# A change to a kernel

A Trainium2 kernel in raw Bass. Each change is traced through the code before it is run; then its result is given, and at the end why.

## The inputs

From the reference program:

~~~python
kernel_name = 'mk_xattn_ffn_d2_seqx_r8_758b27'
~~~

The reference program's inputs, by name, type and shape:

~~~text
x: float32 [32, 64, 512]
ctx_4096: float32 [32, 64, 512]
L0_ffn_lora_A: float32 [8, 16, 512]
L0_ffn_lora_B: float32 [8, 512, 16]
L0_ffn_W: float32 [512, 512]
L0_ffn_bias: float32 [512]
L0_ffn_lora_weights: float32 [8]
L1_xattn_Wq: float32 [512, 512]
L1_xattn_bq: float32 [512]
L1_xattn_Wk: float32 [512, 128]
L1_xattn_bk: float32 [128]
L1_xattn_Wv: float32 [512, 128]
L1_xattn_bv: float32 [128]
L1_xattn_Wo: float32 [512, 512]
L1_xattn_bo: float32 [512]
L1_ffn_gate_w: float32 [512, 8]
L1_ffn_up_w: float32 [512, 1024]
L1_ffn_down_w: float32 [1024, 512]
L1_ffn_fc1_w: float32 [512, 256]
L1_ffn_fc2_w: float32 [256, 512]
L1_ffn_expert_w: float32 [256, 256]
L1_ffn_ln_gamma: float32 [512]
L1_ffn_ln_beta: float32 [512]
~~~

## The kernel

This version passes the check below. Parts that the changes do not touch are left out, as marked.

~~~python
from contextlib import ExitStack
import concourse.bass as bass
import numpy as np
from concourse import mybir
ALU = mybir.AluOpType
ACT = mybir.ActivationFunctionType
AX = mybir.AxisListType
F32 = mybir.dt.float32
F32R = mybir.dt.float32r
BF16 = mybir.dt.bfloat16
P = 128
BATCHES, SEQ, D = 32, 64, 512
TOKENS = BATCHES * SEQ
NT = TOKENS // P
DC = D // P
TOP = 8
ADAPT, RANK = 8, 16
LORA_SCALE = 32 / RANK
NKV, GROUPS, HD = 8, 4, 16
KVW = NKV * HD
PAIRS = NKV // 2
INNER, LAT, EXPERTS = 1024, 256, 8
IC = INNER // P
EPS = 1e-5
REMOVED = -3.0e38
REMOVED_BELOW = -1.0e38
Q0, K0, V0, W0, DFT = 0, P, 3 * P, 7 * P, 9 * P
ICORR0, IOUT0, SEL0, FIRST = 0, 256, 384, 896
IDENT0, HEAD0, ONES0, HALF0, EPS0, SMALL = 896, 1024, 1032, 1064, 1065, 1066
def transform(n, inputs, swapped):
    h = n // 2
    m = np.zeros((inputs, n))
    s = np.arange(inputs)
    for f in range(h + 1):
        m[:, f] = np.cos(2 * np.pi * ((f * s) % n) / n)
    for f in range(1, h):
        m[:, h + f] = -np.sin(2 * np.pi * ((f * s) % n) / n)
    return np.roll(m, h, axis=1) if swapped else m
# ... lines 39 to 52 left out
def constants():
    dft = np.zeros((P, DFT))
    ends = lambda m: np.concatenate([m[:SEQ - 1], m[SEQ - 1:].sum(0, keepdims=True)])
    small = np.zeros((P, SMALL))
# ... lines 57 to 65 left out
        small[:, IOUT0 + SEQ * j:IOUT0 + SEQ * (j + 1)] = inverse(2 * SEQ, SEQ, j, -1)
    small[:, IDENT0:IDENT0 + P] = np.eye(P)
    small[:, HEAD0:HEAD0 + NKV] = np.repeat(np.eye(NKV), HD, axis=0)
    small[:, ONES0:ONES0 + 2 * HD] = np.kron(np.eye(2), np.ones((SEQ, HD)))
    for p in range(PAIRS):
        for h in range(2):
            small[2 * p + h, SEL0 + P * p + SEQ * h:SEL0 + P * p + SEQ * (h + 1)] = 1.0
    small[:, HALF0], small[:, EPS0] = -0.5, EPS
    return dft.astype(np.float32), small.astype(np.float32)
def wait(eng, sem, value):
    if not (isinstance(value, int) and value <= 0):
        eng.wait_ge(sem, value)
def build(nc, x, ctx_in, lora_a, lora_b, w0, b0, lora_w, wq, bq, wk, bk, wv, bv, wo, bo,
# ... lines 79 to 82 left out
    x2_rows = nc.dram_tensor("x2_rows", [TOKENS, D], F32, kind="Internal").ap()
    with ExitStack() as ctx:
        def sb(name, shape, dt=F32, stack=ctx):
            return stack.enter_context(nc.sbuf_tensor(name, shape, dt))
        def sem(name):
            return ctx.enter_context(nc.semaphore(name))
        bank = [ctx.enter_context(nc.psum_tensor(f"bank{i}", [P, 512], F32)) for i in range(6)]
        wide = ctx.enter_context(nc.psum_tensor("wide", [P, 1024], F32))
        bank += [wide[:, 0:512], wide[:, 512:1024]]
        small = sb("small", [P, SMALL - FIRST])
        selb = sb("selb", [NKV, PAIRS * P], BF16)
        ident = small[:, IDENT0 - FIRST:IDENT0 - FIRST + P]
        head_of = small[:, HEAD0 - FIRST:HEAD0 - FIRST + NKV]
        ones_bd = small[:, ONES0 - FIRST:ONES0 - FIRST + 2 * HD]
        half, eps = (small[:, c - FIRST:c - FIRST + 1] for c in (HALF0, EPS0))
        bq_all = sb("bq_all", [P, D])
        bkv_all = sb("bkv_all", [P, 2 * KVW])
        bo_all = sb("bo_all", [P, D])
        gamma_all = sb("gamma_all", [P, D])
        beta_all = sb("beta_all", [P, D])
# ... lines 103 to 123 left out
        xn1, qf, x2 = sb("xn1", [P, D]), sb("qf", [P, D]), sb("x2", [P, D])
# ... lines 125 to 133 left out
        first = one("first", [P, FIRST])
# ... lines 135 to 151 left out
        bn2, mv2, va2, rs2 = one("bn2", [P, 6]), one("mv2", [P, 2]), one("va2", [P, 1]), one("rs2", [P, 1])
        pass1.close()
        down_h, down_l = sb("down_h", [P, IC * D], F32R), sb("down_l", [P, IC * D], F32R)
        qt_h, qt_l = sb("qt_h", [P, D], F32R), sb("qt_l", [P, D], F32R)
        qt_b = sb("qt_b", [P, D], BF16)
        kt_h, kt_l = sb("kt_h", [P, P], F32R), sb("kt_l", [P, P], F32R)
        kbd_h, kbd_l = sb("kbd_h", [P, 2, D], F32R), sb("kbd_l", [P, 2, D], F32R)
        kbd_b = sb("kbd_b", [P, 2, D], BF16)
        gmax = sb("gmax", [P, GROUPS * NKV])
        ngm = sb("ngm", [NKV, GROUPS * P], BF16)
        probs = sb("probs", [P, 2, PAIRS, GROUPS * SEQ])
        vbd = sb("vbd", [P, 2, PAIRS, 2, HD])
        y = sb("y", [P, GROUPS, 2, SEQ])
        y_h, y_l = sb("y_h", [P, D], F32R), sb("y_l", [P, D], F32R)
        x2_res, x3, x3b, x3c, xn4 = (sb(n, [P, D]) for n in ("x2_res", "x3", "x3b", "x3c", "xn4"))
        t4_h, t4_l = sb("t4_h", [P, D], F32R), sb("t4_l", [P, D], F32R)
        logits, lg, rw = sb("logits", [P, EXPERTS]), sb("lg", [P, TOP]), sb("rw", [P, 1])
        stage2 = sb("stage2", [P, INNER + 2 * D])
        act2, routed, z = stage2[:, 0:INNER], stage2[:, INNER:INNER + D], stage2[:, INNER + D:]
        ht_h, ht_l = sb("ht_h", [P, D], F32R), sb("ht_l", [P, D], F32R)
        bn4, mv4, va4, rs4 = (sb(n, [P, w]) for n, w in (("bn4", 6), ("mv4", 2), ("va4", 1), ("rs4", 1)))
        bn5, mv5, va5, rs5 = (sb(n, [P, w]) for n, w in (("bn5", 6), ("mv5", 2), ("va5", 1), ("rs5", 1)))
        SEMS = """stage2_in stage2_hi stage2_lo vbd_zero
            tile_loaded ctx2_loaded res2_loaded out_stored
            bn3_s mv3_s va3_s rs3_s xn3_s bn4_s mv4_s va4_s rs4_s xn4_s bn5_s mv5_s va5_s rs5_s zn_s
            ct_ps ct_hi ct_lo kv_ps kv_s qx_ps qx_hi qx_lo qy_ps q_s
            qkt_ps kt_hi kt_lo qt_hi qt_lo qt_bs kbd_s vbd_s g_ps gmax_s gmt_ps ngm_s s_ps probs_s
            pv_ps den_s y_s y_hi y_lo wo_ps x2b_s x3_s x3b_s x3c_s
            t4_ps t4_hi t4_lo u_ps relu_s h_s gate_ps lg_s top_s rw_s rt_out_ps routed_s
            ht_ps ht_hi ht_lo dn_ps z_s zg_s o_s
            const_in dft_loaded first_in merge_in lora_in bcast_in stage_in dft_hi dft_lo sel_ready gate_split
            bt_ps coef_ready bt_ready ext_ps ext_ready ef_ps ef_ready w0_ps w0_hi w0_lo rt_ps rt_hi rt_lo
            fct_ps fct_ready stage_hi stage_lo
            x_loaded ctx_loaded res_loaded bn1_s mv1_s va1_s rs1_s xn1_s x_hi x_lo c_hi c_lo
            q_ps qf_s k_ps prod_s v_ps vf_s corr_ps tops_s rep_s shift_s exp_s mask_s sum_s inv_s wgt_s
            wt_ps wt_hi wt_lo wf_ps prod2_s o_ps x1_s bn2_s mv2_s va2_s rs2_s xn2_s x1b_s
            xt_ps xt_hi xt_lo ffn_ps x2_s x2_stored""".split()
        S = {name: sem(name) for name in SEMS}
        block = ctx.enter_context(nc.Block())
        def rows(dram, t):
            return dram[bass.ts(t, P), :]
        LEAD, PEELED = 3, 4
        def pass1_loop(eng, body, peeled=lambda i: None):
            for i in range(-LEAD, PEELED):
                body(i)
                peeled(i)
            with eng.Fori(PEELED, NT - LEAD - 1) as i:
                body(i)
            for i in range(NT - LEAD - 1, NT + 1):
                body(i)
                peeled(i)
        W_BANK, V_BANK = (3, 0), (1, 2, 3, 0)
        def live(t):
            return not isinstance(t, int) or 0 <= t < NT
        def min_tiles(n, t):
            return n * (min(t, NT) if isinstance(t, int) else t)
        LEAD2 = 4
        EARLY = NT - 2
        def early(i, later=0):
            return isinstance(i, int) and i == EARLY + later
        def turned_bank(t, bank_of_ctx):
            first_tile = isinstance(t, int) and t == 0
            return bank[(1 if first_tile else 7) if bank_of_ctx else (4 if first_tile else 5)]
        def down_staged(i):
            return isinstance(i, int) and i < 3 - LEAD2
        def pass2_loop(eng, body, peeled=lambda i: None):
            for i in range(1 - LEAD2, 2):
                body(i)
                peeled(i)
            with eng.Fori(2, NT - LEAD2) as i:
                body(i)
            for i in range(NT - LEAD2, NT + 1):
                body(i)
# ... lines 225 to 231 left out
        WEIGHTS = {
# ... lines 233 to 239 left out
        STAGED = {i: n + 1 for n, i in enumerate(WEIGHTS)}
        LANDED = {i: 16 * sum(len(w[0]) for k, w in WEIGHTS.items() if k <= i) for i in WEIGHTS}
        def staged_before(i):
            return isinstance(i, int) and i - 1 in WEIGHTS
        @block.sync
        def _(sp):
            sp.dma_start(small[:], small_in[:, FIRST:SMALL]).then_inc(S["const_in"], 16)
            sp.dma_start(x_in[:], rows(x_rows, 0)).then_inc(S["x_loaded"], 16)
            sp.dma_start(stage[0][:, 0:DFT], dft_in).then_inc(S["dft_loaded"], 16)
            sp.dma_start(ctx_t[:], rows(ctx_rows, 0)).then_inc(S["ctx_loaded"], 16)
            sp.dma_start(first[:], small_in[:, 0:FIRST]).then_inc(S["first_in"], 16)
            def load2(t):
                if live(t):
                    if isinstance(t, int) and t < 2:
                        sp.wait_ge(S["x2_stored"], 16 * (t + 1))
                        sp.wait_ge(S["xn1_s"], NT)
                        sp.wait_ge(S["c_lo"], NT)
                    wait(sp, S["qx_ps"], t)
                    sp.dma_start(xn3[:], rows(x2_rows, t)).then_inc(S["tile_loaded"], 16)
                    wait(sp, S["ct_ps"], t)
                    sp.dma_start(ctx2[:], rows(ctx_rows, t)).then_inc(S["ctx2_loaded"], 16)
            def body(i):
# ... lines 262 to 268 left out
                if live(t):
                    sp.wait_ge(S["x2_s"], t + 1)
                    sp.dma_start(rows(x2_rows, t), x2[:]).then_inc(S["x2_stored"], 16)
                if early(i, 1):
                    load2(1)
# ... lines 274 to 281 left out
            def peeled(i):
                if i == -3:
                    sp.dma_start(w0_raw[:], w0.rearrange("(c p) d -> p c d", p=P)).then_inc(S["lora_in"], 16)
                    sp.dma_start(a_raw[:], lora_a.rearrange("n r d -> (n r) d")).then_inc(S["lora_in"], 16)
                    for c in range(DC):
                        sp.dma_start(b_raw[:, c, :].rearrange("p (n r) -> p n r", n=ADAPT),
                                     lora_b[:, c * P:(c + 1) * P, :].rearrange("n o r -> o n r")
                                     ).then_inc(S["lora_in"], 16)
                    for n in range(ADAPT):
                        sp.dma_start(coef[n * RANK:(n + 1) * RANK, :],
                                     lora_w[n:n + 1].rearrange("(a b) -> a b", a=1).to_broadcast([RANK, 1])
                                     ).then_inc(S["lora_in"], 16)
                    sp.dma_start(b0_all[:], b0.rearrange("(a n) -> a n", a=1).to_broadcast([P, D])
                                 ).then_inc(S["bcast_in"], 16)
                if i == -2:
                    sp.dma_start(ex_raw[:], expert_w.rearrange("(c p) n -> p c n", p=P)).then_inc(S["merge_in"], 16)
                    sp.dma_start(fc2_raw[:], fc2_w.rearrange("(c p) n -> p c n", p=P)).then_inc(S["merge_in"], 16)
                    sp.dma_start(fc1_raw[:], fc1_w.rearrange("(c p) n -> p c n", p=P)).then_inc(S["merge_in"], 16)
                    sp.dma_start(gate_raw[:], gate_w.rearrange("(c p) n -> p c n", p=P)).then_inc(S["merge_in"], 16)
                    for tile, dram in ((bq_all[:], bq), (bkv_all[:, 0:KVW], bk), (bkv_all[:, KVW:2 * KVW], bv),
                                       (bo_all[:], bo), (gamma_all[:], gamma), (beta_all[:], beta)):
                        sp.dma_start(tile, dram.rearrange("(a n) -> a n", a=1).to_broadcast([P, tile.shape[1]])
                                     ).then_inc(S["bcast_in"], 16)
                if i in WEIGHTS:
                    sp.wait_ge(S["dft_lo"], 1)
                    wait(sp, S["stage_lo"], 2 * (STAGED[i] - 1))
                    for tile, dram in WEIGHTS[i][0]:
                        sp.dma_start(tile, dram).then_inc(S["stage_in"], 16)
            pass1_loop(sp, body, peeled)
            def body2(i):
                if not isinstance(i, int) or i + 4 >= 2:
                    load2(i + 4)
                t = i + 2
                if live(t):
                    wait(sp, S["x3_s"], t)
                    sp.dma_start(x2_res[:], rows(x2_rows, t)).then_inc(S["res2_loaded"], 16)
                t = i - 1
                if live(t):
                    sp.wait_ge(S["o_s"], t + 1)
                    sp.dma_start(rows(out_rows, t), z[:]).then_inc(S["out_stored"], 16)
            def peeled2(i):
                if i == 1 - LEAD2:
                    sp.wait_ge(S["x2_stored"], 16 * NT)
                    sp.wait_ge(S["stage_lo"], 2 * len(WEIGHTS))
                if down_staged(i):
                    c = i + LEAD2 - 1
                    wait(sp, S["stage2_lo"], c)
                    sp.dma_start(stage2[:].rearrange("p (c n) -> p c n", c=DC), down_v[:, DC * c:DC * (c + 1), :]
                                 ).then_inc(S["stage2_in"], 16)
            pass2_loop(sp, body2, peeled2)
            sp.wait_ge(S["out_stored"], 16 * NT)
        @block.scalar
        def _(act):
            act.wait_ge(S["dft_loaded"], 16)
            act.activation(dft_h[:], stage[0][:, 0:DFT], ACT.Copy).then_inc(S["dft_hi"], 1)
            act.wait_ge(S["first_in"], 16)
            act.activation(selb[:], first[0:NKV, SEL0:SEL0 + PAIRS * P], ACT.Copy).then_inc(S["sel_ready"], 1)
            def context_high(t):
                if live(t):
                    act.wait_ge(S["ct_ps"], t + 1)
                    wait(act, S["kv_ps"], t)
                    act.activation(ct_h[:], turned_bank(t, True)[:], ACT.Copy).then_inc(S["ct_hi"], 1)
            def query_high(t):
                if live(t):
                    act.wait_ge(S["qx_ps"], t + 1)
                    wait(act, S["qy_ps"], t)
                    act.activation(xt_h[:], turned_bank(t, False)[:], ACT.Copy).then_inc(S["qx_hi"], 1)
            def value_spectrum(t, parts):
                for n in parts:
                    act.wait_ge(S["v_ps"], 4 * t + n + 1)
                    act.activation(vf[:, n // 2, n % 2, :], bank[V_BANK[n]][:], ACT.Copy).then_inc(S["vf_s"], 1)
            def body(i):
                t = i + 2
                if live(t):
                    act.wait_ge(S["q_ps"], t + 1)
                    wait(act, S["prod_s"], 2 * t)
                    act.activation(qf[:], bank[0][:], ACT.Copy).then_inc(S["qf_s"], 1)
                if staged_before(i):
                    act.wait_ge(S["stage_in"], LANDED[i - 1])
                    if i > 1:
                        act.wait_ge(S["rt_lo"], DC)
                    target = WEIGHTS[i - 1][1]
                    act.activation(target, stage[0][:, 0:target.shape[1]], ACT.Copy).then_inc(S["stage_hi"], 1)
                t = i
                if live(t):
                    act.wait_ge(S["xt_ps"], t + 1)
                    wait(act, S["ffn_ps"], t)
                    act.activation(x1t_h[:], bank[5][:], ACT.Copy).then_inc(S["xt_hi"], 1)
                if early(i):
                    context_high(0)
# ... lines 372 to 392 left out
                if live(t):
                    act.wait_ge(S["wt_ps"], t + 1)
                    wait(act, S["wf_ps"], 2 * t)
                    act.activation(wt_h[:], bank[5][:], ACT.Copy).then_inc(S["wt_hi"], 1)
            def peeled(i):
                if i == -2:
# ... lines 399 to 402 left out
                if i == -1:
                    act.wait_ge(S["merge_in"], 64)
                    act.activation(gate_hl[:, :, 0, :], gate_raw[:], ACT.Copy).then_inc(S["gate_split"], 1)
                    act.wait_ge(S["ext_ps"], 1)
                    act.activation(ex_t[:].rearrange("p a b -> p (a b)"), bank[7][:], ACT.Copy).then_inc(S["ext_ready"], 1)
                    for c in range(2):
                        act.wait_ge(S["ef_ps"], c + 1)
                        act.activation(ex_fc2[:, c, :], bank[6 + c][:], ACT.Copy).then_inc(S["ef_ready"], 1)
                    for c in range(2):
                        act.wait_ge(S["fct_ps"], c + 1)
                        act.activation(fc1_t[:, c, :], bank[6 + c][:], ACT.Copy).then_inc(S["fct_ready"], 1)
                    for c in range(DC):
                        act.wait_ge(S["rt_ps"], c + 1)
                        act.activation(rt_h[:, c * D:(c + 1) * D], bank[6 + c % 2][:], ACT.Copy
                                       ).then_inc(S["rt_hi"], 1)
            pass1_loop(act, body, peeled)
            act.wait_ge(S["x2_s"], NT)
            def body2(i):
                t = i + 1
                if live(t):
                    act.wait_ge(S["t4_ps"], t + 1)
                    wait(act, S["rt_out_ps"], t)
                    act.activation(t4_h[:], bank[4][:], ACT.Copy).then_inc(S["t4_hi"], 1)
                t = i + 3
                if live(t):
                    act.wait_ge(S["qkt_ps"], t + 1)
                    wait(act, S["kbd_s"], 6 * t)
                    act.activation(kt_h[:], bank[1][:, 0:P], ACT.Copy).then_inc(S["kt_hi"], 1)
                    wait(act, S["s_ps"], 2 * t)
                    act.activation(qt_h[:], bank[0][:], ACT.Copy).then_inc(S["qt_hi"], 1)
                    wait(act, S["g_ps"], 4 * t)
                    act.activation(qt_b[:], bank[0][:], ACT.Copy).then_inc(S["qt_bs"], 1)
                t = i
                if live(t):
                    act.wait_ge(S["ht_ps"], 2 * t + 1)
                    wait(act, S["dn_ps"], 2 * t)
                    act.activation(ht_h[:], bank[5][:], ACT.Copy).then_inc(S["ht_hi"], 1)
                    wait(act, S["o_s"], t)
                    act.wait_ge(S["x3b_s"], t + 1)
                    act.activation(x3c[:], x3b[:], ACT.Copy).then_inc(S["x3c_s"], 1)
                context_high(i + 4)
                if down_staged(i):
                    c = i + LEAD2 - 1
                    act.wait_ge(S["stage2_in"], 16 * (c + 1))
                    act.activation(down_h[:, DC * D * c:DC * D * (c + 1)], stage2[:], ACT.Copy).then_inc(S["stage2_hi"], 1)
                t = i + 2
                if live(t):
                    act.wait_ge(S["y_s"], 2 * t + 2)
                    wait(act, S["wo_ps"], t)
                    act.activation(y_h[:], y[:].rearrange("p g b q -> p (g b q)"), ACT.Copy).then_inc(S["y_hi"], 1)
                t = i + 1
                if live(t):
                    if isinstance(t, int) and t == 0:
                        act.wait_ge(S["stage2_lo"], 2)
                    wait(act, S["ht_ps"], 2 * t)
                    for c in range(2):
# ... lines 459 to 461 left out
                if live(t):
                    act.wait_ge(S["ht_ps"], 2 * t + 2)
                    act.wait_ge(S["dn_ps"], 2 * t + 1)
                    act.activation(ht_h[:], bank[5][:], ACT.Copy).then_inc(S["ht_hi"], 1)
                query_high(i + 4)
                t = i + 3
                if live(t):
                    act.wait_ge(S["gmt_ps"], t + 1)
                    wait(act, S["s_ps"], 2 * t)
                    act.activation(ngm[:], bank[1][0:NKV, :], ACT.Copy, scale=-1.0).then_inc(S["ngm_s"], 1)
                    act.wait_ge(S["s_ps"], 2 * t + 1)
                    wait(act, S["pv_ps"], 2 * t)
                    act.activation(probs[:, 0].rearrange("p a b -> p (a b)"), wide[:], ACT.Exp, scale=HD ** -0.5
                                   ).then_inc(S["probs_s"], 1)
                t = i + 1
                if live(t):
                    act.wait_ge(S["rt_out_ps"], t + 1)
                    act.wait_ge(S["rw_s"], t + 1)
                    wait(act, S["z_s"], t)
                    act.activation(routed[:], bank[4][:], ACT.Copy, scale=rw[:]).then_inc(S["routed_s"], 1)
                t = i + 3
                if live(t):
                    act.wait_ge(S["s_ps"], 2 * t + 2)
                    act.activation(probs[:, 1].rearrange("p a b -> p (a b)"), wide[:], ACT.Exp, scale=HD ** -0.5
                                   ).then_inc(S["probs_s"], 1)
            pass2_loop(act, body2)
        @block.gpsimd
        def _(pool):
            def rstd(t, mv, var, rs, n):
                pool.wait_ge(S[f"mv{n}_s"], t + 1)
                pool.tensor_tensor(var[:], mv[:, 1:2], eps, ALU.add).then_inc(S[f"va{n}_s"], 1)
                pool.wait_ge(S[f"va{n}_s"], t + 1)
                pool.tensor_tensor(rs[:], var[:], half, ALU.pow).then_inc(S[f"rs{n}_s"], 1)
            pool.wait_ge(S["const_in"], 16)
            def body(i):
                t = i + 3
# ... lines 498 to 520 left out
            def low_half(i, part):
                hi, lo = WEIGHTS[i][1:]
                n = lo.shape[1] // 2
                k = slice(n * part, n * (part + 1))
                pool.wait_ge(S["stage_hi"], STAGED[i])
                pool.tensor_tensor(lo[:, k], stage[0][:, k], hi[:, k].bitcast(F32), ALU.subtract
                                   ).then_inc(S["stage_lo"], 1)
            pass1_loop(pool, body)
            pool.wait_ge(S["x2_s"], NT)
            heads = head_of.unsqueeze(2).to_broadcast([P, NKV, SEQ])
            def body2(i):
                t = i - 1
                if live(t):
                    pool.wait_ge(S["zn_s"], t + 1)
                    pool.tensor_tensor(z[:], z[:], gamma_all[:], ALU.mult).then_inc(S["zg_s"], 1)
                    pool.wait_ge(S["zg_s"], t + 1)
                    pool.wait_ge(S["x3c_s"], t + 1)
                    pool.tensor_tensor(z[:], z[:], x3c[:], ALU.add).then_inc(S["o_s"], 1)
                t = i + 3
                if live(t):
                    def spread(out, kt, b):
                        k = kt[:, SEQ * b:SEQ * (b + 1)].bitcast(F32).unsqueeze(1).to_broadcast([P, NKV, SEQ])
                        pool.tensor_tensor(out[:, b, :].rearrange("p (h k) -> p h k", h=NKV), k, heads, ALU.mult
                                           ).then_inc(S["kbd_s"], 1)
                    pool.wait_ge(S["kt_hi"], t + 1)
                    wait(pool, S["g_ps"], 4 * t)
                    spread(kbd_b, kt_h, 0)
                    spread(kbd_b, kt_h, 1)
                t = i + 4
                if live(t):
                    rstd(t, mv3, va3, rs3, 3)
                t = i + 2
                if live(t):
                    pool.wait_ge(S["y_hi"], t + 1)
                    wait(pool, S["wo_ps"], t)
                    pool.tensor_tensor(y_l[:], y[:].rearrange("p g b q -> p (g b q)"), y_h[:].bitcast(F32),
                                       ALU.subtract).then_inc(S["y_lo"], 1)
                    pool.wait_ge(S["res2_loaded"], 16 * (t + 1))
                    pool.tensor_tensor(x2_res[:], x2_res[:], bo_all[:], ALU.add).then_inc(S["x2b_s"], 1)
                t = i + 1
                if live(t):
                    pool.wait_ge(S["x3_s"], t + 1)
                    wait(pool, S["x3c_s"], t)
                    pool.tensor_tensor(x3b[:], x3[:], beta_all[:], ALU.add).then_inc(S["x3b_s"], 1)
                t = i + 3
                if live(t):
                    wait(pool, S["s_ps"], 2 * t)
                    spread(kbd_h, kt_h, 0)
                    spread(kbd_h, kt_h, 1)
                    pool.wait_ge(S["kt_lo"], t + 1)
                    spread(kbd_l, kt_l, 0)
                    spread(kbd_l, kt_l, 1)
                t = i + 2
                if live(t):
                    rstd(t, mv4, va4, rs4, 4)
                t = i + 1
                if live(t):
                    pool.wait_ge(S["relu_s"], 2 * t + 2)
                    pool.tensor_tensor(act2[:], act2[:], act2[:], ALU.mult).then_inc(S["h_s"], 1)
                t = i
                if live(t):
                    rstd(t, mv5, va5, rs5, 5)
            pass2_loop(pool, body2)
        def wait_alone(eng, sem, value, done, times):
            value = value if isinstance(value, int) else eng.snap(eng.to_reg(value))
            eng.wait_ge(done, times)
            wait(eng, sem, value)
        @block.vector
        def _(dve):
            def context_low(t):
                if live(t):
                    dve.wait_ge(S["ct_hi"], t + 1)
                    wait(dve, S["kv_ps"], t)
                    dve.tensor_tensor(ct_l[:], turned_bank(t, True)[:], ct_h[:].bitcast(F32), ALU.subtract
                                      ).then_inc(S["ct_lo"], 1)
                    dve.wait_ge(S["tile_loaded"], 16 * (t + 1))
                    dve.bn_stats(bn3[:], xn3[:]).then_inc(S["bn3_s"], 1)
                    wait_alone(dve, S["bn3_s"], t + 1, S["x_loaded"], 16)
                    dve.bn_aggr(mv3[:], bn3[:]).then_inc(S["mv3_s"], 1)
            def normalised(t):
                if live(t):
                    dve.wait_ge(S["rs3_s"], t + 1)
                    dve.tensor_scalar(xn3[:], xn3[:], mv3[:, 0:1], rs3[:], ALU.subtract, ALU.mult
                                      ).then_inc(S["xn3_s"], 1)
            def keys_values(t):
                if live(t):
                    dve.wait_ge(S["kv_ps"], t + 1)
                    wait(dve, S["qkt_ps"], t)
                    wait(dve, S["vbd_s"], t)
                    dve.tensor_tensor(kv_sb[:], bank[2][:, 0:2 * KVW], bkv_all[:], ALU.add).then_inc(S["kv_s"], 1)
                    dve.wait_ge(S["qx_hi"], t + 1)
                    wait(dve, S["qy_ps"], t)
                    dve.tensor_tensor(xt_l[:], turned_bank(t, False)[:], xt_h[:].bitcast(F32), ALU.subtract
                                      ).then_inc(S["qx_lo"], 1)
            def queries(t):
                if live(t):
                    dve.wait_ge(S["qy_ps"], t + 1)
                    wait(dve, S["qkt_ps"], t)
                    dve.tensor_tensor(q_sb[:].rearrange("p (g h d) -> p h g d", g=GROUPS, h=NKV),
                                      bank[0][:].rearrange("p (h g d) -> p h g d", g=GROUPS, h=NKV),
                                      bq_all[:].rearrange("p (h g d) -> p h g d", g=GROUPS, h=NKV), ALU.add
                                      ).then_inc(S["q_s"], 1)
# ... lines 623 to 725 left out
            def peeled(i):
# ... lines 727 to 739 left out
                if i == -1:
                    dve.wait_ge(S["gate_split"], 1)
                    dve.tensor_tensor(gate_hl[:, :, 1, :], gate_raw[:], gate_hl[:, :, 0, :].bitcast(F32), ALU.subtract
                                      ).then_inc(S["gate_split"], 1)
                    for c in range(DC):
                        dve.wait_ge(S["rt_hi"], c + 1)
# ... lines 746 to 748 left out
            pass1_loop(dve, body, peeled)
            dve.wait_ge(S["x2_s"], NT)
            dve.memset(vbd[:], 0.0).then_inc(S["vbd_zero"], 1)
            dve.wait_ge(S["vbd_zero"], 1)
            def maxima(t, groups):
                for g in groups:
                    dve.wait_ge(S["g_ps"], 4 * t + g + 1)
                    dve.tensor_reduce(gmax[:, NKV * g:NKV * (g + 1)],
                                      bank[g % 2][:].rearrange("p (h k) -> p h k", h=NKV), AX.X, ALU.max
                                      ).then_inc(S["gmax_s"], 1)
            def body2(i):
                t = i + 1
                if live(t):
                    dve.wait_ge(S["t4_hi"], t + 1)
                    wait(dve, S["rt_out_ps"], t)
                    dve.tensor_tensor(t4_l[:], bank[4][:], t4_h[:].bitcast(F32), ALU.subtract).then_inc(S["t4_lo"], 1)
                t = i + 3
                if live(t):
                    dve.wait_ge(S["kt_hi"], t + 1)
                    wait(dve, S["kbd_s"], 6 * t)
                    dve.tensor_tensor(kt_l[:], bank[1][:, 0:P], kt_h[:].bitcast(F32), ALU.subtract).then_inc(S["kt_lo"], 1)
                    dve.wait_ge(S["qt_bs"], t + 1)
                    wait(dve, S["s_ps"], 2 * t)
                    dve.tensor_tensor(qt_l[:], bank[0][:], qt_h[:].bitcast(F32), ALU.subtract).then_inc(S["qt_lo"], 1)
                t = i
                if live(t):
                    dve.wait_ge(S["ht_hi"], 2 * t + 1)
                    wait(dve, S["dn_ps"], 2 * t)
                    dve.tensor_tensor(ht_l[:], bank[5][:], ht_h[:].bitcast(F32), ALU.subtract).then_inc(S["ht_lo"], 1)
                context_low(i + 4)
                t = i + 2
                if live(t):
                    wait(dve, S["y_lo"], t)
                    for b in range(2):
                        part = bank[2 + b][:].rearrange("p (n g q) -> p n g q", n=2, g=GROUPS)
                        dve.wait_ge(S["pv_ps"], 2 * t + b + 1)
                        dve.reciprocal(y[:, :, b, :], part[:, 1]).then_inc(S["den_s"], 1)
                        dve.wait_ge(S["den_s"], 2 * t + b + 1)
                        dve.tensor_tensor(y[:, :, b, :], part[:, 0], y[:, :, b, :], ALU.mult).then_inc(S["y_s"], 1)
                normalised(i + 4)
                t = i + 1
# ... lines 790 to 799 left out
                if live(t):
                    wait(dve, S["gmt_ps"], t)
                    maxima(t, (0, 1))
                t = i + 2
                if live(t):
                    dve.wait_ge(S["wo_ps"], t + 1)
                    dve.wait_ge(S["x2b_s"], t + 1)
                    wait(dve, S["x3b_s"], t)
                    dve.tensor_tensor(x3[:], bank[2][:], x2_res[:], ALU.add).then_inc(S["x3_s"], 1)
                    dve.wait_ge(S["x3_s"], t + 1)
                    dve.bn_stats(bn4[:], x3[:]).then_inc(S["bn4_s"], 1)
# ... lines 811 to 859 left out
        def _(pe):
            def split_product(out_ps, w_hi, w_lo, m_hi, m_lo, start, stop):
                pe.matmul(out_ps, w_hi, m_hi, start=start, stop=False)
                pe.matmul(out_ps, w_hi, m_lo, start=False, stop=False)
                return pe.matmul(out_ps, w_lo, m_hi, start=False, stop=stop)
# ... lines 865 to 867 left out
            def cols(w, c, n):
                return w[:, c * n:(c + 1) * n]
            def turn_context(t):
                if live(t):
                    pe.wait_ge(S["ctx2_loaded"], 16 * (t + 1))
                    wait(pe, S["probs_s"], 2 * (t - 1))
                    if isinstance(t, int) and t == 0:
                        pe.wait_ge(S["vf_s"], 4 * NT)
                        pe.wait_ge(S["rep_s"], NT)
                    for c in range(DC):
                        last = pe.transpose(cols(turned_bank(t, True), c, P), cols(ctx2, c, P), ident)
                    last.then_inc(S["ct_ps"], 1)
# ... lines 880 to 892 left out
            def queries(t):
                if live(t):
                    pe.wait_ge(S["qx_lo"], t + 1)
                    wait(pe, S["gmax_s"], 4 * t)
                    for c in range(DC):
                        last = split_product(bank[0][:], cols(xt_h, c, P), cols(xt_l, c, P),
                                             cols(wq_h, c, D), cols(wq_l, c, D), c == 0, c == DC - 1)
                    last.then_inc(S["qy_ps"], 1)
            def transform(out_ps, col, hi, lo):
                w = slice(col, col + P)
                return split_product(out_ps[:], dft_h[:, w], dft_l[:, w], hi[:], lo[:], True, True)
# ... lines 904 to 1023 left out
            def capped(n, t):
                return n * (min(max(t, 0), NT) if isinstance(t, int) else t)
            def body2(i):
# ... lines 1027 to 1063 left out
                if live(t):
                    pe.wait_ge(S["t4_lo"], t + 1)
                    wait(pe, S["probs_s"], capped(2, t + 2))
                    for n in range(2):
                        if n == 1:
# ... lines 1069 to 1081 left out
                def rough_scores(t, g):
                    for b in range(2):
                        last = pe.matmul(bank[g % 2][SEQ * b:SEQ * (b + 1), :],
                                         qt_b[:, P * g + SEQ * b:P * g + SEQ * (b + 1)], kbd_b[:, b, :],
                                         start=True, stop=True)
                    last.then_inc(S["g_ps"], 1)
                def down(t, part):
                    for c in range(DC):
                        last = split_product(bank[3][:], cols(ht_h, c, P), cols(ht_l, c, P),
                                             cols(down_h, DC * part + c, D), cols(down_l, DC * part + c, D),
                                             part == 0 and c == 0, part == 1 and c == DC - 1)
                    last.then_inc(S["dn_ps"], 1)
                t = i + 3
                if live(t):
                    pe.wait_ge(S["kbd_s"], 6 * t + 2)
                    pe.wait_ge(S["qt_bs"], t + 1)
                    pe.wait_ge(S["qt_lo"], t + 1)
                    pe.wait_ge(S["kt_lo"], t + 1)
                    for g in (0, 1):
                        rough_scores(t, g)
                t = i
# ... lines 1103 to 1109 left out
                if live(t):
                    pe.wait_ge(S["y_lo"], t + 1)
                    for g in range(GROUPS):
                        last = split_product(bank[2][:], cols(y_h, g, P), cols(y_l, g, P),
                                             cols(wo_h, g, D), cols(wo_l, g, D), g == 0, g == GROUPS - 1)
                    last.then_inc(S["wo_ps"], 1)
                t = i
                if live(t):
# ... lines 1118 to 1121 left out
                if live(t):
                    for g in (2, 3):
                        pe.wait_ge(S["gmax_s"], 4 * t + g - 1)
                        rough_scores(t, g)
                t = i + 1
# ... lines 1127 to 1134 left out
                if live(t):
                    pe.wait_ge(S["gmax_s"], 4 * t + 4)
                    for g in range(GROUPS):
                        last = pe.transpose(bank[1][0:NKV, P * g:P * (g + 1)], cols(gmax, g, NKV), ident)
                    last.then_inc(S["gmt_ps"], 1)
                t = i
                if live(t):
                    pe.wait_ge(S["ht_lo"], 2 * t + 2)
                    down(t, 1)
                def scores(t, b):
                    for p in range(PAIRS):
                        ps = wide[:, 256 * p:256 * (p + 1)]
                        k = slice(P * p, P * (p + 1))
                        by_group = lambda a: a[:].rearrange("r (g b q) -> r g b q", g=GROUPS, b=2)[:, :, b, :]
                        split_product(ps, kbd_h[:, b, k], kbd_l[:, b, k], by_group(qt_h), by_group(qt_l), True, False)
                        last = pe.matmul(ps, selb[:, k], by_group(ngm), start=False, stop=True)
                    last.then_inc(S["s_ps"], 1)
                t = i + 3
                if live(t):
                    pe.wait_ge(S["kbd_s"], 6 * t + 6)
                    pe.wait_ge(S["qt_lo"], t + 1)
                    pe.wait_ge(S["ngm_s"], t + 1)
                    wait(pe, S["relu_s"], 2 * (t - 1))
                    scores(t, 0)
                queries(i + 4)
                t = i + 3
                if live(t):
                    pe.wait_ge(S["probs_s"], 2 * t + 1)
                    scores(t, 1)
            pass2_loop(pe, body2)
_INS = ["x", "ctx_4096", "L0_ffn_lora_A", "L0_ffn_lora_B", "L0_ffn_W", "L0_ffn_bias", "L0_ffn_lora_weights",
# ... lines 1166 to 1168 left out
def kernel(**inputs):
# ... lines 1170 to 1175 left out
    dft, small = constants()
    named = [(name, _np.ascontiguousarray(inputs[name])) for name in _INS] + [("dft", dft), ("small", small)]
    for name, a in named:
        arrays[f"in_{name}"] = a
        args.append(nc.dram_tensor(f"in_{name}", a.shape, _mybir.dt.from_np(a.dtype), kind="ExternalInput").ap())
    out = nc.dram_tensor("out", (BATCHES, SEQ, D), _mybir.dt.float32, kind="ExternalOutput").ap()
# ... lines 1182 to 1184 left out
~~~

## The check

Each version is built for the chip and then run in the instruction-level simulator with its race detector on. The run must end, and the outputs must be finite and agree with the reference within bounds. A version can fail by a data race, a semaphore race, a deadlock, NaN or inf, wrong values, a read of memory that it has not written, or a refusal by the build. The simulator fills memory that was never written with NaN and refuses most reads of bytes that still belong to an earlier tile.

## Change 1, to the kernel above

~~~diff
--- before.py
+++ after.py
@@ -25,8 +25,11 @@
 REMOVED = -3.0e38
 REMOVED_BELOW = -1.0e38
 Q0, K0, V0, W0, DFT = 0, P, 3 * P, 7 * P, 9 * P
-ICORR0, IOUT0, SEL0, FIRST = 0, 256, 384, 896
-IDENT0, HEAD0, ONES0, HALF0, EPS0, SMALL = 896, 1024, 1032, 1064, 1065, 1066
+ICORR0, IOUT0, FIRST = 0, 256, 384
+IDENT0, HEAD0, PAIR0, ONES0, HALF0, EPS0, SEL0 = 384, 512, 520, 522, 554, 555, 556
+SMALL = SEL0 + PAIRS * P
+STACK = 2 * HD
+GUARD = 3 * STACK
 def transform(n, inputs, swapped):
     h = n // 2
     m = np.zeros((inputs, n))
@@ -69,7 +72,8 @@
     small[:, ONES0:ONES0 + 2 * HD] = np.kron(np.eye(2), np.ones((SEQ, HD)))
     for p in range(PAIRS):
         for h in range(2):
-            small[2 * p + h, SEL0 + P * p + SEQ * h:SEL0 + P * p + SEQ * (h + 1)] = 1.0
+            small[GUARD + 2 * p + h, SEL0 + P * p + SEQ * h:SEL0 + P * p + SEQ * (h + 1)] = 1.0
+    small[:, PAIR0:PAIR0 + 2] = np.tile(np.repeat(np.eye(2), HD, axis=0), (PAIRS, 1))
     small[:, HALF0], small[:, EPS0] = -0.5, EPS
     return dft.astype(np.float32), small.astype(np.float32)
 def wait(eng, sem, value):
@@ -89,10 +93,10 @@
         bank = [ctx.enter_context(nc.psum_tensor(f"bank{i}", [P, 512], F32)) for i in range(6)]
         wide = ctx.enter_context(nc.psum_tensor("wide", [P, 1024], F32))
         bank += [wide[:, 0:512], wide[:, 512:1024]]
-        small = sb("small", [P, SMALL - FIRST])
-        selb = sb("selb", [NKV, PAIRS * P], BF16)
+        small = sb("small", [P, SEL0 - FIRST])
         ident = small[:, IDENT0 - FIRST:IDENT0 - FIRST + P]
         head_of = small[:, HEAD0 - FIRST:HEAD0 - FIRST + NKV]
+        head_of_pair = small[:, PAIR0 - FIRST:PAIR0 - FIRST + 2]
         ones_bd = small[:, ONES0 - FIRST:ONES0 - FIRST + 2 * HD]
         half, eps = (small[:, c - FIRST:c - FIRST + 1] for c in (HALF0, EPS0))
         bq_all = sb("bq_all", [P, D])
@@ -155,14 +159,18 @@
         qt_h, qt_l = sb("qt_h", [P, D], F32R), sb("qt_l", [P, D], F32R)
         qt_b = sb("qt_b", [P, D], BF16)
         kt_h, kt_l = sb("kt_h", [P, P], F32R), sb("kt_l", [P, P], F32R)
-        kbd_h, kbd_l = sb("kbd_h", [P, 2, D], F32R), sb("kbd_l", [P, 2, D], F32R)
+        k_pairs = x2[0:GUARD].rearrange("r (p n) -> r p n", p=PAIRS)
+        k_stack = sb("k_stack", [P, PAIRS, 2, P], F32R)
+        q_stack = sb("q_stack", [P, PAIRS, D], F32R)
         kbd_b = sb("kbd_b", [P, 2, D], BF16)
         gmax = sb("gmax", [P, GROUPS * NKV])
-        ngm = sb("ngm", [NKV, GROUPS * P], BF16)
         probs = sb("probs", [P, 2, PAIRS, GROUPS * SEQ])
         vbd = sb("vbd", [P, 2, PAIRS, 2, HD])
-        y = sb("y", [P, GROUPS, 2, SEQ])
-        y_h, y_l = sb("y_h", [P, D], F32R), sb("y_l", [P, D], F32R)
+        with ExitStack() as tmp:
+            y = sb("y", [P, GROUPS, 2, SEQ], stack=tmp)
+        y_l = sb("y_l", [P, D], F32R)
+        y_flat = y[:].rearrange("p g b q -> p (g b q)")
+        y_h = sb("y_h", [P, D], F32R)
         x2_res, x3, x3b, x3c, xn4 = (sb(n, [P, D]) for n in ("x2_res", "x3", "x3b", "x3c", "xn4"))
         t4_h, t4_l = sb("t4_h", [P, D], F32R), sb("t4_l", [P, D], F32R)
         logits, lg, rw = sb("logits", [P, EXPERTS]), sb("lg", [P, TOP]), sb("rw", [P, 1])
@@ -175,11 +183,11 @@
             tile_loaded ctx2_loaded res2_loaded out_stored
             bn3_s mv3_s va3_s rs3_s xn3_s bn4_s mv4_s va4_s rs4_s xn4_s bn5_s mv5_s va5_s rs5_s zn_s
             ct_ps ct_hi ct_lo kv_ps kv_s qx_ps qx_hi qx_lo qy_ps q_s
-            qkt_ps kt_hi kt_lo qt_hi qt_lo qt_bs kbd_s vbd_s g_ps gmax_s gmt_ps ngm_s s_ps probs_s
+            sel_in sel_s qs_s kp_s qkt_ps kt_hi kt_lo qt_hi qt_lo qt_bs kbd_s vbd_s g_ps gmax_s gmt_ps ngm_s s_ps probs_s
             pv_ps den_s y_s y_hi y_lo wo_ps x2b_s x3_s x3b_s x3c_s
             t4_ps t4_hi t4_lo u_ps relu_s h_s gate_ps lg_s top_s rw_s rt_out_ps routed_s
             ht_ps ht_hi ht_lo dn_ps z_s zg_s o_s
-            const_in dft_loaded first_in merge_in lora_in bcast_in stage_in dft_hi dft_lo sel_ready gate_split
+            const_in dft_loaded first_in merge_in lora_in bcast_in stage_in dft_hi dft_lo  gate_split
             bt_ps coef_ready bt_ready ext_ps ext_ready ef_ps ef_ready w0_ps w0_hi w0_lo rt_ps rt_hi rt_lo
             fct_ps fct_ready stage_hi stage_lo
             x_loaded ctx_loaded res_loaded bn1_s mv1_s va1_s rs1_s xn1_s x_hi x_lo c_hi c_lo
@@ -243,7 +251,7 @@
             return isinstance(i, int) and i - 1 in WEIGHTS
         @block.sync
         def _(sp):
-            sp.dma_start(small[:], small_in[:, FIRST:SMALL]).then_inc(S["const_in"], 16)
+            sp.dma_start(small[:], small_in[:, FIRST:SEL0]).then_inc(S["const_in"], 16)
             sp.dma_start(x_in[:], rows(x_rows, 0)).then_inc(S["x_loaded"], 16)
             sp.dma_start(stage[0][:, 0:DFT], dft_in).then_inc(S["dft_loaded"], 16)
             sp.dma_start(ctx_t[:], rows(ctx_rows, 0)).then_inc(S["ctx_loaded"], 16)
@@ -314,6 +322,8 @@
                 t = i + 2
                 if live(t):
                     wait(sp, S["x3_s"], t)
+                    if isinstance(t, int) and t == 0:
+                        sp.wait_ge(S["sel_s"], 1)
                     sp.dma_start(x2_res[:], rows(x2_rows, t)).then_inc(S["res2_loaded"], 16)
                 t = i - 1
                 if live(t):
@@ -323,6 +333,7 @@
                 if i == 1 - LEAD2:
                     sp.wait_ge(S["x2_stored"], 16 * NT)
                     sp.wait_ge(S["stage_lo"], 2 * len(WEIGHTS))
+                    sp.dma_start(x2_res[GUARD:, :], small_in[GUARD:, SEL0:SMALL]).then_inc(S["sel_in"], 16)
                 if down_staged(i):
                     c = i + LEAD2 - 1
                     wait(sp, S["stage2_lo"], c)
@@ -334,8 +345,12 @@
         def _(act):
             act.wait_ge(S["dft_loaded"], 16)
             act.activation(dft_h[:], stage[0][:, 0:DFT], ACT.Copy).then_inc(S["dft_hi"], 1)
-            act.wait_ge(S["first_in"], 16)
-            act.activation(selb[:], first[0:NKV, SEL0:SEL0 + PAIRS * P], ACT.Copy).then_inc(S["sel_ready"], 1)
+            def stack(out, halves, parts):
+                for part in parts:
+                    for p in range(PAIRS):
+                        last = act.activation(out[STACK * part:STACK * (part + 1), p, :],
+                                              halves[STACK * p:STACK * (p + 1), :].bitcast(F32), ACT.Copy)
+                return last
             def context_high(t):
                 if live(t):
                     act.wait_ge(S["ct_ps"], t + 1)
@@ -426,9 +441,9 @@
                 t = i + 3
                 if live(t):
                     act.wait_ge(S["qkt_ps"], t + 1)
-                    wait(act, S["kbd_s"], 6 * t)
+                    wait(act, S["kbd_s"], 3 * t)
                     act.activation(kt_h[:], bank[1][:, 0:P], ACT.Copy).then_inc(S["kt_hi"], 1)
-                    wait(act, S["s_ps"], 2 * t)
+                    wait(act, S["qt_lo"], t)
                     act.activation(qt_h[:], bank[0][:], ACT.Copy).then_inc(S["qt_hi"], 1)
                     wait(act, S["g_ps"], 4 * t)
                     act.activation(qt_b[:], bank[0][:], ACT.Copy).then_inc(S["qt_bs"], 1)
@@ -445,11 +460,34 @@
                     c = i + LEAD2 - 1
                     act.wait_ge(S["stage2_in"], 16 * (c + 1))
                     act.activation(down_h[:, DC * D * c:DC * D * (c + 1)], stage2[:], ACT.Copy).then_inc(S["stage2_hi"], 1)
+                t = i + 3
+                if live(t):
+                    if isinstance(t, int) and t == 0:
+                        act.wait_ge(S["x2_stored"], 16 * NT)
+                        act.wait_ge(S["sel_in"], 16)
+                        for p in range(PAIRS):
+                            act.activation(q_stack[GUARD:, p, :], x2_res[GUARD:, :], ACT.Copy, scale=0.0)
+                        for b in range(2):
+                            sel = act.activation(k_stack[GUARD:, :, b, :], x2_res[GUARD:, :].rearrange("r (p n) -> r p n", p=PAIRS), ACT.Copy)
+                        sel.then_inc(S["sel_s"], 1)
+                    wait(act, S["kbd_s"], 3 * t)
+                    act.wait_ge(S["kt_hi"], t + 1)
+                    stack(k_pairs, kt_h, (0, 2))
+                    act.wait_ge(S["kt_lo"], t + 1)
+                    stack(k_pairs, kt_l, (1,)).then_inc(S["kp_s"], 1)
+                    wait(act, S["s_ps"], 2 * t)
+                    act.wait_ge(S["qt_hi"], t + 1)
+                    stack(q_stack, qt_h, (0,))
                 t = i + 2
                 if live(t):
                     act.wait_ge(S["y_s"], 2 * t + 2)
                     wait(act, S["wo_ps"], t)
-                    act.activation(y_h[:], y[:].rearrange("p g b q -> p (g b q)"), ACT.Copy).then_inc(S["y_hi"], 1)
+                    act.activation(y_h[:], y_flat, ACT.Copy).then_inc(S["y_hi"], 1)
+                t = i + 3
+                if live(t):
+                    stack(q_stack, qt_h, (1,))
+                    act.wait_ge(S["qt_lo"], t + 1)
+                    stack(q_stack, qt_l, (2,)).then_inc(S["qs_s"], 1)
                 t = i + 1
                 if live(t):
                     if isinstance(t, int) and t == 0:
@@ -468,7 +506,11 @@
                 if live(t):
                     act.wait_ge(S["gmt_ps"], t + 1)
                     wait(act, S["s_ps"], 2 * t)
-                    act.activation(ngm[:], bank[1][0:NKV, :], ACT.Copy, scale=-1.0).then_inc(S["ngm_s"], 1)
+                    act.wait_ge(S["sel_s"], 1)
+                    for p in range(PAIRS):
+                        last = act.activation(q_stack[GUARD:GUARD + NKV, p, :], bank[1][0:NKV, :],
+                                              ACT.Copy, scale=-1.0)
+                    last.then_inc(S["ngm_s"], 1)
                     act.wait_ge(S["s_ps"], 2 * t + 1)
                     wait(act, S["pv_ps"], 2 * t)
                     act.activation(probs[:, 0].rearrange("p a b -> p (a b)"), wide[:], ACT.Exp, scale=HD ** -0.5
@@ -553,7 +595,7 @@
                 if live(t):
                     pool.wait_ge(S["y_hi"], t + 1)
                     wait(pool, S["wo_ps"], t)
-                    pool.tensor_tensor(y_l[:], y[:].rearrange("p g b q -> p (g b q)"), y_h[:].bitcast(F32),
+                    pool.tensor_tensor(y_l[:], y_flat, y_h[:].bitcast(F32),
                                        ALU.subtract).then_inc(S["y_lo"], 1)
                     pool.wait_ge(S["res2_loaded"], 16 * (t + 1))
                     pool.tensor_tensor(x2_res[:], x2_res[:], bo_all[:], ALU.add).then_inc(S["x2b_s"], 1)
@@ -564,12 +606,13 @@
                     pool.tensor_tensor(x3b[:], x3[:], beta_all[:], ALU.add).then_inc(S["x3b_s"], 1)
                 t = i + 3
                 if live(t):
+                    pool.wait_ge(S["kp_s"], t + 1)
                     wait(pool, S["s_ps"], 2 * t)
-                    spread(kbd_h, kt_h, 0)
-                    spread(kbd_h, kt_h, 1)
-                    pool.wait_ge(S["kt_lo"], t + 1)
-                    spread(kbd_l, kt_l, 0)
-                    spread(kbd_l, kt_l, 1)
+                    pool.tensor_tensor(k_stack[0:GUARD].rearrange("r p b (h k) -> r (p b) h k", h=2),
+                                       k_pairs.rearrange("r p (b k) -> r (p b) k", b=2).unsqueeze(2)
+                                       .to_broadcast([GUARD, 2 * PAIRS, 2, SEQ]),
+                                       head_of_pair[0:GUARD].unsqueeze(1).unsqueeze(3)
+                                       .to_broadcast([GUARD, 2 * PAIRS, 2, SEQ]), ALU.mult).then_inc(S["kbd_s"], 1)
                 t = i + 2
                 if live(t):
                     rstd(t, mv4, va4, rs4, 4)
@@ -765,10 +808,10 @@
                 t = i + 3
                 if live(t):
                     dve.wait_ge(S["kt_hi"], t + 1)
-                    wait(dve, S["kbd_s"], 6 * t)
+                    wait(dve, S["kbd_s"], 3 * t)
                     dve.tensor_tensor(kt_l[:], bank[1][:, 0:P], kt_h[:].bitcast(F32), ALU.subtract).then_inc(S["kt_lo"], 1)
                     dve.wait_ge(S["qt_bs"], t + 1)
-                    wait(dve, S["s_ps"], 2 * t)
+                    wait(dve, S["qs_s"], t)
                     dve.tensor_tensor(qt_l[:], bank[0][:], qt_h[:].bitcast(F32), ALU.subtract).then_inc(S["qt_lo"], 1)
                 t = i
                 if live(t):
@@ -778,7 +821,7 @@
                 context_low(i + 4)
                 t = i + 2
                 if live(t):
-                    wait(dve, S["y_lo"], t)
+                    wait(dve, S["wo_ps"], t)
                     for b in range(2):
                         part = bank[2 + b][:].rearrange("p (n g q) -> p n g q", n=2, g=GROUPS)
                         dve.wait_ge(S["pv_ps"], 2 * t + b + 1)
@@ -1093,7 +1136,7 @@
                     last.then_inc(S["dn_ps"], 1)
                 t = i + 3
                 if live(t):
-                    pe.wait_ge(S["kbd_s"], 6 * t + 2)
+                    pe.wait_ge(S["kbd_s"], 3 * t + 2)
                     pe.wait_ge(S["qt_bs"], t + 1)
                     pe.wait_ge(S["qt_lo"], t + 1)
                     pe.wait_ge(S["kt_lo"], t + 1)
@@ -1143,16 +1186,15 @@
                     down(t, 1)
                 def scores(t, b):
                     for p in range(PAIRS):
-                        ps = wide[:, 256 * p:256 * (p + 1)]
-                        k = slice(P * p, P * (p + 1))
-                        by_group = lambda a: a[:].rearrange("r (g b q) -> r g b q", g=GROUPS, b=2)[:, :, b, :]
-                        split_product(ps, kbd_h[:, b, k], kbd_l[:, b, k], by_group(qt_h), by_group(qt_l), True, False)
-                        last = pe.matmul(ps, selb[:, k], by_group(ngm), start=False, stop=True)
+                        last = pe.matmul(wide[:, 256 * p:256 * (p + 1)], k_stack[:, p, b, :],
+                                         q_stack[:, p, :].rearrange("r (g b q) -> r g b q", g=GROUPS, b=2)[:, :, b, :],
+                                         start=True, stop=True)
                     last.then_inc(S["s_ps"], 1)
                 t = i + 3
                 if live(t):
-                    pe.wait_ge(S["kbd_s"], 6 * t + 6)
-                    pe.wait_ge(S["qt_lo"], t + 1)
+                    pe.wait_ge(S["kbd_s"], 3 * t + 3)
+                    pe.wait_ge(S["sel_s"], 1)
+                    pe.wait_ge(S["qs_s"], t + 1)
                     pe.wait_ge(S["ngm_s"], t + 1)
                     wait(pe, S["relu_s"], 2 * (t - 1))
                     scores(t, 0)
~~~

### Trace

1. The hunks in order:
- Constants: SEL0 moves to 556, FIRST becomes 384, PAIR0=520, SMALL=1068, STACK=32, GUARD=96. Selector rows move to 96+2p+h.
- SBUF: `small` is 172 columns. `selb`, `ngm`, `kbd_h`, `kbd_l` go. `k_stack` [128,4,2,128], `q_stack` [128,4,512] and view `k_pairs` on `x2[0:96]` come. `y` is freed before `y_l` is allocated.
- Semaphores: `sel_in`, `sel_s`, `qs_s`, `kp_s` come, `sel_ready` goes.
- sync: selector load into `x2_res[96:]`, and a `sel_s` wait before the first residual load.
- scalar: the `first_in` wait goes, stack copies come, ngm goes to `q_stack[96:104]`.
- gpsimd: four spreads become one product. `kbd_s` is 3 per tile.
- vector: waits on `kbd_s` 3t, `qs_s` t, `wo_ps` t.
- tensor: one matmul per pair, with new waits.

2. Column layout. IDENT 384..512, HEAD 512..520, PAIR 520..522, ONES 522..554, HALF 554, EPS 555, SEL 556..1068 do not overlap. `first` holds 0..384: ICORR 0..256, IOUT 256..384. The `small` load `FIRST:SEL0` is 172 wide, equal to the tile. `dft_lo  gate_split` has two blanks, which `split()` accepts.

3. Space. Before: kbd 8192, selb 1024, ngm 1024, y 2048, small 680, in all 12968 bytes per partition. After: k_stack 4096, q_stack 8192, small 688, in all 12976 with y sharing y_l. Growth is 8 bytes, and `first` shrinks by 2048 in pass 1.

4. Does the algebra hold? Heads 2p and 2p+1 are rows 32p..32p+31 of kt and qt. K parts 0 and 2 are high, 1 is low; q parts 0 and 1 are high, 2 is low. The contraction gives kh·qh + kl·qh + kh·ql, the three products of `split_product`. Rows 96.. multiply selector row 2p+h by negated maxima row 2p+h. Rows 104..127 are zero on both sides. Equal.

5. Shapes of the pool product: output `r p b (h k) -> r (p b) h k` is [96,8,2,64]; k is [96,8,64] unsqueezed to [96,8,1,64]; the mask [96,2] becomes [96,1,2,1]. The mask at row 32j+r is head r//16, as `np.tile(np.repeat(...))` builds it. Both SBUF inputs start in quadrant 0. No PSUM operand is used.

6. Scalar operand starts: copies start at 32p and land at 0, 32 or 64; ngm reads bank 1 partitions 0..7 and writes 96..103. All lie at quadrant starts and every partition comes from dim 0. Matmul operands are F32R on both sides, 128 rows, 256 output columns in one bank; two pairs share a bank with disjoint columns and no continued group, so the PSUM flags are harmless.

7. Who writes rows 96..127 before PE reads? At i=-3, t=0, scalar waits `sel_in` 16, zeroes `q_stack[96:]` from finite loaded data times 0.0, writes both b halves of `k_stack[96:]`, and increments `sel_s`. PE waits `sel_s` 1. The maxima overwrite waits `sel_s` 1 on scalar itself, covering the write-after-write. Pool writes only rows 0:96, so the selectors survive.

8. `x2_res` at the start. The selector DMA follows `x2_stored` 16*NT and `stage_lo`. The t=0 residual load at i=-2 waits `sel_s` 1, which follows scalar's reads and `sel_in`. Could this hang? SP issues `sel_in` in peeled2(-3), before body2(-2). Scalar before `sel_s` needs `qkt_ps` 1, `ct_ps` 2, `kv_ps` 1 and `stage2_in` 16, among others; tile 1 was loaded in pass 1 and the stage2 load is also in peeled2(-3). No cycle.

9. `k_pairs` over `x2`: scalar waits `x2_stored` 16*NT before the first copy. Tile t waits `kbd_s` 3t, after pool's read of tile t-1. Pool reads after `kp_s` t+1, placed on the last of twelve copies; the Trainium skill's PSUM page calls the scalar queue strict FIFO, and the last copy stands behind the others.

10. `kbd_s` counts: two rough spreads, then one product. At t=0: 2 then 3; t=5: 17 then 18; t=NT-1: 3NT-1 then 3NT. PE waits 3t+2 and 3t+3, matching. `kt_l` is rewritten after `kbd_s` 3t, which follows `kp_s`, hence scalar's reads of it. `kt_h` is closed the same way.

11. `qt_h` rewrite waits `qt_lo` t for vector; scalar's own stack reads precede it, and scalar also passed `s_ps` 2t-1, which PE raised after `qs_s` t. `qt_l` rewrite waits `qs_s` t. `q_stack` part 0 waits `s_ps` 2t, and parts 1, 2 and ngm follow. `k_stack` on pool waits `s_ps` 2t. Reads of fresh `qt_h` and `kt_h` on scalar have explicit waits on `qt_hi` and `kt_hi`, needed for same-engine reads.

12. `y` and `y_l` share bytes. Vector writes y for t after `wo_ps` t, so PE has read the old `y_l`; `wo_ps` implies `y_lo` and `y_hi`, so scalar's and pool's reads are over. Pool then subtracts in place element for element, after `y_hi` t+1. PE waits `y_lo` t+1. `y_h` is a separate tile.

13. Deadlock in a middle trip, t=i+3. Scalar's first stack needs kt_lo (vector, early) and s_ps 2t (previous trip). It stands before `y_hi`, so pool reaches its product: pool waits `y_hi`, then old x3 counts, then `kp_s`. The later stack needs `qt_lo` t+1, which needs `qt_bs` t+1 and `qs_s` t, both earlier on scalar. Vector's `y` needs `wo_ps` t' for t'=i+2, raised last trip. PE's rough scores need only two `kbd_s` of the tile. No loop closes in the printed lines.

14. The removed `first_in` wait: did something inherit it? Readers of `first` are tensor instructions in lines left out; `first_in` stays in SEMS. Whether they wait directly or leaned on scalar cannot be decided. The same goes for any leftover use of `sel_ready`.

15. Weighing. Every count, shape and alias in print closes. The riskiest new access is pool's in-place `y_l` over the bytes of `y`, closed by `wait(dve, S["wo_ps"], t)`; next is `x2_res[GUARD:]`, closed by `sp.wait_ge(S["sel_s"], 1)`. The remaining doubt is the unseen users of `first`. The forecast is a pass.

Verdict before the run: it passes the check (chance of passing: 80 in 100).

### Result

The version passed the check.

## Why change 1 passed

A near version failed with a data race:

~~~text
RaceCondition: Single-core race (core 0)
READ(kt_h) without proper synchronization with prior op WRITE(kt_h) which is Activation instruction #183, but this READ is only synchronized with Activation instructions through #182.
Prior Instruction I-609 : ACT Activation wait:S[qkt_ps]>=1 out=[dt.float32r@kt_h_set:[[128, 128], [1, 128]]] in=[dt.float32@bank1_set:[[512, 128], [1, 128]], 0, 1, 0] func=ActivationFunctionType.Copy  update:S[kt_hi]++1
Current Instruction I-625 : ACT Activation out=[dt.float32@x2_set:[[512, 32], [1, 128]]] in=[dt.float32@kt_h_set:[[128, 32], [1, 128]], 0, 1, 0] func=ActivationFunctionType.Copy 
~~~

From that version to this one:

~~~diff
--- before.py
+++ after.py
@@ -472,8 +472,10 @@
                         sel.then_inc(S["sel_s"], 1)
                     wait(act, S["kbd_s"], 3 * t)
+                    act.wait_ge(S["kt_hi"], t + 1)
                     stack(k_pairs, kt_h, (0, 2))
                     act.wait_ge(S["kt_lo"], t + 1)
                     stack(k_pairs, kt_l, (1,)).then_inc(S["kp_s"], 1)
                     wait(act, S["s_ps"], 2 * t)
+                    act.wait_ge(S["qt_hi"], t + 1)
                     stack(q_stack, qt_h, (0,))
                 t = i + 2
@@ -505,4 +507,5 @@
                     act.wait_ge(S["gmt_ps"], t + 1)
                     wait(act, S["s_ps"], 2 * t)
+                    act.wait_ge(S["sel_s"], 1)
                     for p in range(PAIRS):
                         last = act.activation(q_stack[GUARD:GUARD + NKV, p, :], bank[1][0:NKV, :],
~~~

The easiest place to break is the new scalar stack copying. `stack(k_pairs, kt_h, (0, 2))` reads `kt_h`, which the same engine wrote at `act.activation(kt_h[:], bank[1][:, 0:P], ACT.Copy)`. Program order on that engine does not order the read after the write; a wait or an explicit drain must. Here that is `act.wait_ge(S["kt_hi"], t + 1)`.

The near version lacked it. Its message names the pair: write I-609, which updates `kt_hi`, and read I-625 into 32 partitions of `x2`. The read was synchronized only through Activation #182, and the write is #183. The rule comes from the message. The Trainium skill's Vector engine page agrees that same-engine read-after-write needs a semaphore and measured stale ScalarE accumulator reads. Whether these copies, with others between, read stale on a chip is not run.

The near diff also adds `act.wait_ge(S["qt_hi"], t + 1)` before the `q_stack` copies and `act.wait_ge(S["sel_s"], 1)` before the maxima overwrite zeroed rows. The message names neither pair, so their separate need is likely, not run.

In the kernel before the change, scalar never read `kt_h` in the printed lines. Pool and vector did, behind `kt_hi`; the printed tensor lines read `kbd_b`, `kbd_h` and `kbd_l` instead.

The trace in hindsight. The forecast was right. Step 11 decided it: it says reads of fresh `qt_h` and `kt_h` on scalar have explicit waits "needed for same-engine reads"; step 7 does the same for `sel_s`. Recounted: SBUF 12968 to 12976 bytes, `kbd_s` 3t+2 and 3t+3, and twelve copies before `kp_s`.

Step 14 rested on left-out lines: it placed the readers of `first` among tensor instructions unseen. The run settles its two doubts for the simulator: no race appeared on `first`, and no leftover use of `sel_ready` stopped the build.

To carry over. When a change makes an engine other than TensorE read or overwrite a buffer that the same engine wrote earlier, look for a wait on a semaphore raised by that write or by a later instruction that proves it complete, or for an explicit drain, since program order alone does not satisfy the race detector.
